# A change to a kernel

A Trainium2 kernel in raw Bass. Each change is traced through the code before it is run; then its result is given, and at the end why.

## The inputs

From the reference program:

~~~python
kernel_name = 'mk_conv_seq_d2_conv_nhwc384_r2_1a9451'
~~~

The reference program's inputs, by name, type and shape:

~~~text
x: float32 [8, 32, 32, 192]
L0_conv_w1: float32 [32, 17, 8, 24, 24, 2]
L0_conv_b1: float32 [32, 17, 8, 24, 2]
L0_conv_norm1_w: float32 [192]
L0_conv_norm1_b: float32 [192]
L0_conv_norm2_w: float32 [192]
L0_conv_norm2_b: float32 [192]
L0_conv_mlp_w1: float32 [192, 768]
L0_conv_mlp_b1: float32 [768]
L0_conv_mlp_w2: float32 [768, 192]
L0_conv_mlp_b2: float32 [192]
L1_conv_norm1_scale: float32 [192]
L1_conv_norm1_bias: float32 [192]
L1_conv_Wu: float32 [192, 192]
L1_conv_bu: float32 [192]
L1_conv_Wg: float32 [192, 192]
L1_conv_bg: float32 [192]
L1_conv_A: float32 [192, 192]
L1_conv_norm2_scale: float32 [192]
L1_conv_norm2_bias: float32 [192]
L1_conv_mlp_w1: float32 [192, 768]
L1_conv_mlp_b1: float32 [768]
L1_conv_mlp_w2: float32 [768, 192]
L1_conv_mlp_b2: float32 [192]
~~~

## The kernel

This version passes the check below. Parts that the changes do not touch are left out, as marked.

~~~python
import itertools
from contextlib import ExitStack
import numpy as np
import concourse.bass as bass
from concourse import mybir
F32 = mybir.dt.float32
F32R = mybir.dt.float32r
ALU = mybir.AluOpType
ACT = mybir.ActivationFunctionType
P = 128
B, H, W, C = 8, 32, 32, 192
WF = W // 2 + 1
NB, BS = 8, 24
HID = 4 * C
TOK = B * H * W
NT = TOK // P
TPB = NT // B
HH = P // W
HALF = C // 2
NH = NB // 2
NG = WF // 2
GT = 4
# ... lines 23 to 25 left out
MT = HID // P
C1 = C - P
STEPS = 8
RING = 4
EPS0, EPS1 = 1e-5, 1e-6
def dft_tables():
    h = np.arange(H)
    th = 2 * np.pi * np.outer(h, h) / H
    co, si = np.cos(th) / np.sqrt(H), np.sin(th) / np.sqrt(H)
    fw, iw = np.zeros((W, W)), np.zeros((W, W))
    for k in range(W // 2):
        fw[:, 2 * k] = co[:, k]
        iw[2 * k, :] = co[k] * (1 if k == 0 else 2)
        if k:
            fw[:, 2 * k + 1] = -si[:, k]
            iw[2 * k + 1, :] = -2 * si[k]
    fw[:, 1], iw[1, :] = co[:, W // 2], co[W // 2]
# ... lines 43 to 69 stand in the diff
        s[HALF + n, 1, n] = 1
    s = s.reshape(HALF + NH, -1)
    s[0:HALF, 0:NH] = np.kron(np.eye(NH), np.ones((BS, 1)))
    return s.astype(np.float32)
def passed(eng, sem, value):
    if not isinstance(value, int) or value > 0:
        eng.wait_ge(sem, value)
def words(tile_):
    return itertools.cycle([tile_[:, k:k + 1] for k in range(tile_.shape[1])])
def held(nc, dve, scratch, sem, value):
    passed(dve, sem, value)
# ... lines 81 to 88 left out
class Shared:
    def __init__(self, nc, ctx, t):
        sb = lambda name, shape, dt=F32: ctx.enter_context(nc.sbuf_tensor(name, shape, dt))
        self.nc, self.t = nc, t
        self.X = sb("X", [P, NT, C])
        self.mv = sb("mv", [P, NT, 2])
        self.ident = sb("ident", [P, P])
        self.inv_w = sb("inv_w", [P, P])
        self.tables = sb("tables", [P, 3])
        self.sem = lambda name: ctx.enter_context(nc.semaphore(name))
        self.columns = {}
# ... lines 100 to 115 left out
    def load_vectors(self, eng):
        t, n = self.t, 0
        loads = [(self.ident[:, :], t["ident"]), (self.inv_w[:, :], t["inv_w"])]
        for name, tile_ in self.columns.items():
            col = lambda a, b: t[name][a:b].rearrange("(c o) -> c o", o=1)
# ... lines 121 to 129 left out
        sb = lambda name, shape, dt=F32: ctx.enter_context(self.nc.sbuf_tensor(name, shape, dt))
# ... lines 131 to 147 left out
    def scan_loads(self):
# ... lines 149 to 152 left out
        loads += [(raw[:, A01_LOWER.start:A01_UPPER.stop], ws["A"][0:P, P:C])]
        for rows, order, diagonal in ((slice(0, C1), "UG", 0), (slice(C1, P), "GU", 1)):
            at = A11.start + C1 * diagonal
            loads += [(raw[rows, at:at + C1], ws["A"][P:C, P:C])]
            loads += [(raw[rows, UG11[diagonal].start + C1 * n:UG11[diagonal].start + C1 * (n + 1)], ws[k][P:C, P:C])
                      for n, k in enumerate(order)]
        loads += [(raw[:, UG01[0].start + C1 * n:UG01[0].start + C1 * (n + 1)], ws[k][0:P, P:C])
                  for n, k in enumerate("UGU")]
        return loads
    def scan_splits(self):
        cuts = [slice(0, SCAN_W // 2), slice(SCAN_W // 2, SCAN_W)]
        return [(self.raw[:, cut], self.wh[:, cut], self.wl[:, cut]) for cut in cuts]
W00, W10 = ({w: slice(2 * P * n + P * k, 2 * P * n + P * (k + 1)) for n, w in enumerate("UGA")} for k in range(2))
A01_UPPER, A01_LOWER = slice(6 * P, 7 * P), slice(6 * P + C1, 7 * P + C1)
A11 = slice(7 * P + C1, 8 * P + C1)
UG01 = [slice(8 * P + C1 * (k + 1), 9 * P + C1 * (k + 1)) for k in range(2)]
UG11 = [slice((9 + k) * P + 2 * C1, (10 + k) * P + 2 * C1) for k in range(2)]
SCAN_W = UG11[1].stop
def build(nc, t, out):
    with ExitStack() as ctx:
        sh = Shared(nc, ctx, t)
        F1 = nc.dram_tensor("rows_spectrum", [P, TPB, B * C], F32, kind="Internal").ap()
# ... lines 175 to 177 left out
        mlp(nc, t, sh, "L0_conv_", "norm2_w", "norm2_b", ACT.Gelu, EPS0, sh.XS, None)
        gated_scan(nc, t, sh)
        mlp(nc, t, sh, "L1_conv_", "norm2_scale", "norm2_bias", ACT.Gelu_apprx_tanh, EPS1, None, out)
def fourier(nc, t, sh, XS, F1):
    X = sh.X
    with ExitStack() as ctx:
        def sb(name, shape, dt=F32):
            return ctx.enter_context(nc.sbuf_tensor(name, shape, dt))
# ... lines 186 to 194 stand in the diff
        gm = sb("gm", [HALF, 2, NH])
        ngm = sb("ngm", [HALF, 2, NH])
        dc = sb("dc", [HALF, 2, NH])
        st = sb("st", [P, TPB, 6])
        mvb = [sb(f"mvb{s}", [P, TPB, 2]) for s in range(2)]
        scratch = words(sb("scratch", [P, 16]))
        sd, rs, shift = ([sb(f"{n}{s}", [P, TPB]) for s in range(2)] for n in ("sd", "rs", "shift"))
        XT = 3
        slab = [XS[:, B * k:B * (k + 1), :] for k in range(XT + 4)]
        xt, xn, d1 = slab[0:XT], slab[XT:XT + 2], slab[XT + 2:XT + 4]
        Wt = [X[0:HALF + NH, NT // RING * r:NT // RING * (r + 1), :].rearrange("p a c -> p (a c)").rearrange(
            "p (k h o r) -> p k h o r", k=2, h=H, o=BS) for r in range(RING)]
        spectrum = [sb("spectrum0", [P, 3 * NH * B * 2 * H]), sh.spectrum]
        S = [spectrum[k][0:HALF + NH, :].rearrange("p (a n b f) -> p a n b f", a=3, n=NH, b=B) for k in range(2)]
        d2 = [sb(f"d2{k}", [P, B, C]) for k in range(2)]
        Y = [sb(f"Y{k}", [P, NH * B, 2, H // 2]) for k in range(2)]
        Z = [sb(f"Z{k}", [P, B, 2, NH, H]) for k in range(2)]
        Zn = sb("Zn", [P, B, NH, H])
        d3 = [sb(f"d3{k}", [P, B * C]) for k in range(2)]
        ps = ctx.enter_context(nc.psum_tensor("psF", [P, 8, 512], F32))
# ... lines 215 to 221 left out
        w_in = [sem(f"w_in{r}") for r in range(RING)]
        hdft, spread_v, spread_a, shifted = sem("hdft"), sem("spread_v"), sem("spread_a"), sem("shifted")
        mixed, relu, turned, inv_done, d3_v, d3_a = (sem(n) for n in ("mixed", "relu", "turned", "inv_done", "d3_v", "d3_a"))
        x_v = t["x"].rearrange("b (t hh) w c -> t (hh w) b c", hh=HH)
        f1_r = F1.rearrange("(g j) t x -> g (j t) x", g=NG)
        w_v = t["L0_conv_w1"].rearrange("h k (s n) i o r -> s k (n i) h (o r)", s=2)
        b_v = t["L0_conv_b1"].rearrange("h k (s n) o r -> s k n h (o r)", s=2)
        units = [(0, 0), (0, 1), None] + [(g, s) for g in range(1, NG) for s in range(2)]
        UNITS, STEP = len(units), 8
        last_of = [2] + [2 * g + 2 for g in range(1, NG)]
        def operations(u, engine):
# ... lines 233 to 242 stand in the diff
            eng.dma_start(XS[g:P:NG, B * k:B * (k + 1), :].rearrange("p b c -> p (b c)"),
                          d3[g % 2][k:P:TPB, :]).then_inc(sh.last_in[k] if g == NG - 1 else sh.rows_in[g % 2], 16)
        block = ctx.enter_context(nc.Block())
        @block.sync
        def _(sp):
            sp.dma_start(fwd_w[:, :], t["fwd_w"]).then_inc(row_table, 16)
            with nc.allow_non_contiguous_dma(reason="vectors as columns"):
                for s in range(2):
                    for dst, name in ((gamma, "L0_conv_norm1_w"), (beta, "L0_conv_norm1_b")):
                        sp.dma_start(dst[:, s:s + 1], t[name].rearrange("(s c o) -> s c o", s=2, o=1)[s]).then_inc(columns_in, 16)
                sp.dma_start(mask[:, :], t["block_ones"][0:HALF, 0:NH]).then_inc(columns_in, 16)
            for k in range(2):
                sp.dma_start(spectrum[k][HALF:HALF + NH, :], t["block_ones"][HALF:HALF + NH, :]).then_inc(ones_in, 16)
            def load_piece(u, i):
                r, k, rows = u % RING, i % 2, slice(H // 4 * (i // 2), H // 4 * (i // 2 + 1))
                s, at = (k, WF - 1) if units[u] is None else (units[u][1], 2 * units[u][0] + k)
                into = Wt[r][:, k].rearrange("p h o r -> p h (o r)")
                sp.dma_start(into[0:HALF, rows], w_v[s, at][:, rows]).then_inc(w_in[r], 16)
                if i < 2:
                    sp.dma_start(into[HALF:HALF + NH], b_v[s, at]).then_inc(w_in[r], 16)
            for i in range(STEP):
                sp.wait_ge(d1_done, 2 * TPB + 2 * i)
                load_piece(0, i)
            sp.wait_ge(d2_in[1], 16)
            for i in range(STEP):
                load_piece(1, i)
            for u in range(2, UNITS):
                for i in range(STEP):
                    sp.wait_ge(mixed, STEP * (u - 2) + i + 1)
                    load_piece(u, i)
            def again(u, half):
                r = u % RING
                sp.dma_start(X[:, B * (2 * r + half):B * (2 * r + half + 1), :], x_v[2 * r + half]).then_inc(sh.x_back[r], 16)
            for n, (u, half) in enumerate(itertools.product((UNITS - 4, UNITS - 3), range(2))):
                sp.wait_ge(mixed, STEP * (UNITS - 2) + 2 * n + 1)
                again(u, half)
# ... lines 279 to 286 stand in the diff
        def _(pool):
            def load(k):
                if k >= XT:
                    pool.wait_ge(normed, TPB // 2 * (k - XT + 1))
                    pool.wait_ge(normed_a, TPB // 2 * (k - XT + 1))
                pool.dma_start(xt[k % XT], x_v[k]).then_inc(x_in[k % XT], 16)
            for k in range(XT):
                load(k)
            for k in range(TPB):
                if k + XT < TPB:
                    load(k + XT)
                pool.wait_ge(d1_done, 4 * (k + 1))
# ... lines 299 to 306 stand in the diff
        @block.scalar
        def _(act):
            act.dma_start(fwd_h[:, :], t["fwd_h"]).then_inc(consts, 16)
            act.dma_start(fwd_h0[:, :], t["fwd_h0"]).then_inc(consts, 16)
            act.dma_start(inv_h[:, :], t["inv_h"]).then_inc(consts, 16)
            def root(k):
                act.wait_ge(eps_in, k + 1)
                nc.scalar.activation(sd[k % 2][:, :], mvb[k % 2][:, :, 1], ACT.Sqrt).then_inc(rooted, 1)
            def normalise(k):
                s = k % 2
                act.wait_ge(recip, 2 * k + 2)
                passed(act, rows_done, 4 * (k - 1))
                for b in range(B // 2, B):
                    nc.scalar.activation(xn[s][:, b, :], xt[k % XT][:, b, :], ACT.Identity, bias=shift[s][:, b:b + 1],
                                         scale=rs[s][:, b:b + 1]).then_inc(normed_a, 1)
            def rows_out(k):
                s = k % 2
                for q in range(4):
                    act.wait_ge(rows_done, 4 * k + q + 1)
                    if q == 0:
                        passed(act, f1_out[s], 16 * (k // 2))
                    nc.scalar.activation(d1[s][:, 2 * q:2 * q + 2, :],
                                         ps[:, 4 * s + q, 0:2 * C].rearrange("p (t c) -> p t c", t=2),
                                         ACT.Copy).then_inc(d1_done, 1)
# ... lines 331 to 334 left out
                    root(k + 1)
                rows_out(k)
            def spectrum_rows(g):
                act.dma_start(d2[g % 2][:, :, :].rearrange("p b c -> p (b c)"), f1_r[g]).then_inc(d2_in[g % 2], 16)
            for s in range(2):
                act.wait_ge(f1_out[s], 16 * TPB // 2)
            for g in range(2):
# ... lines 342 to 348 stand in the diff
                for cut, of in slots(u):
                    for part, n in itertools.product(range(3), range(NH)):
                        scale = (ngm if part == 0 else gm)[:, of, n:n + 1]
                        nc.scalar.activation(S[u % 2][0:HALF, part, n, B // 2:, cut], v[:, int(part != 1), :, cut], ACT.Copy,
                                             scale=scale).then_inc(spread_a, 1)
            def rectify(u):
                if u >= 2:
                    act.wait_ge(turned, u - 1)
                for q in range(2):
                    act.wait_ge(mixed, STEP * u + STEP // 2 * (q + 1))
                    nc.scalar.activation(
# ... lines 360 to 370 stand in the diff
                rectify(u)
                if u + 2 < UNITS:
                    spread(u + 2)
                    for g in range(NG - 2):
                        if u + 2 == last_of[g]:
                            spectrum_rows(g + 2)
                for g in range(NG):
                    if u == last_of[g] + 1:
                        inverse_out(g, 0)
                    elif u == last_of[g] + 2:
# ... lines 381 to 388 stand in the diff
        def _(dve):
            nc.vector.memset(ps[:, 0:4, :].rearrange("p q x -> p (q x)"), 0.0).then_inc(cleared, 1)
            def measure(k):
                s = k % 2
                dve.wait_ge(x_in[k % XT], 16 * (k // XT + 1))
                held(nc, dve, scratch, aggr, TPB * k)
                for b in range(B):
                    nc.vector.bn_stats(st[:, b, :], xt[k % XT][:, b, :]).then_inc(stats, 1)
                passed(dve, normed, TPB // 2 * (k - 1))
                held(nc, dve, scratch, normed_a, TPB // 2 * (k - 1))
                held(nc, dve, scratch, stats, TPB * (k + 1))
                for b in range(B):
# ... lines 401 to 403 left out
            def scales(k):
# ... lines 405 to 408 left out
                nc.vector.scalar_tensor_tensor(shift[s][:, :], mvb[s][:, :, 0], -1.0, rs[s][:, :], ALU.mult,
                                               ALU.mult).then_inc(recip, 1)
            def normalise(k):
                s = k % 2
                passed(dve, rows_done, 4 * (k - 1))
                for b in range(B // 2):
                    nc.vector.tensor_scalar(xn[s][:, b, :], xt[k % XT][:, b, :], mvb[s][:, b, 0:1], rs[s][:, b:b + 1],
                                            ALU.subtract, ALU.mult).then_inc(normed, 1)
# ... lines 417 to 421 left out
                normalise(k)
            dve.wait_ge(columns_in, 16 * 5)
            for s in range(2):
                nc.vector.tensor_scalar(gm[:, s, :], mask[:, :], gamma[:, s:s + 1], None, ALU.mult).then_inc(masked, 1)
                nc.vector.tensor_scalar(dc[:, s, :], mask[:, :], beta[:, s:s + 1], float(np.sqrt(H * W)), ALU.mult,
                                        ALU.mult).then_inc(masked, 1)
            dve.wait_ge(masked, 4)
# ... lines 429 to 435 stand in the diff
                for cut, of in slots(u):
                    for part, n in itertools.product(range(3), range(NH)):
                        scale = (ngm if part == 0 else gm)[:, of, n:n + 1]
                        nc.vector.tensor_scalar(S[u % 2][0:HALF, part, n, 0:B // 2, cut], v[:, int(part != 1), :, cut], scale,
                                                None, ALU.mult).then_inc(spread_v, 1)
                if u < 2:
                    dve.wait_ge(spread_v, spread_by["v"][u] - NH)
                    dve.wait_ge(spread_a, spread_by["a"][u])
                    for n in range(NH):
                        nc.vector.tensor_scalar(S[u][0:HALF, 1, n, :, 0], S[u][0:HALF, 1, n, :, 0], dc[:, u, n:n + 1],
                                                None, ALU.add).then_inc(spread_v, 1)
            def turn(u):
                dve.wait_ge(relu, 2 * (u + 1))
                if units[u] is None:
# ... lines 450 to 465 stand in the diff
                turn(u)
                if u + 2 < UNITS:
                    spread(u + 2)
                for g in range(NG):
                    if u == last_of[g] + 1:
                        inverse_out(g, 0)
                    elif u == last_of[g] + 2:
                        inverse_out(g, 1)
            for half in range(2):
                inverse_out(NG - 1, half)
        @block.tensor
        def _(pe):
            pe.wait_ge(row_table, 16)
            pe.wait_ge(cleared, 1)
            for k in range(TPB):
                s = k % 2
                for q in range(4):
                    pe.wait_ge(normed if q < 2 else normed_a, TPB // 2 * k + 2 * (q % 2) + 2)
                    if q == 0:
                        passed(pe, d1_done, 4 * (k - 1))
                    pe.matmul(ps[:, 4 * s + q, 0:2 * C], fwd_w[:, :],
                              xn[s][:, 2 * q:2 * q + 2, :].rearrange("p t c -> p (t c)"),
                              start=True, stop=True).then_inc(rows_done, 1)
            def spread_done(u):
                pe.wait_ge(spread_v, spread_by["v"][u])
                pe.wait_ge(spread_a, spread_by["a"][u])
            def columns(u):
                g = 0 if units[u] is None else units[u][0]
                pe.wait_ge(d2_in[g % 2], 16 * (g // 2 + 1))
# ... lines 495 to 511 stand in the diff
                spread_done(u)
                if u == 0:
                    pe.wait_ge(ones_in, 32)
                for hl in range(H // 2):
                    q, col = hl // 8, 2 * NH * B * (hl % 8)
                    if hl % 8 == 0 and u >= 2:
                        pe.wait_ge(relu, 2 * (u - 2) + q + 1)
                    for part in range(2):
                        for j in range(4):
                            k, h = j // 2, H // 2 * (j % 2) + hl
                            mm = pe.matmul(ps[H * j:H * j + BS, 2 * (u % 2) + q, col:col + 2 * NH * B],
                                           Wt[r][:, k, h, :, part],
                                           S[u % 2][:, 1 - part:3 - part, :, :, k * H + h].rearrange("p a n b -> p (a n b)"),
                                           start=(part == 0), stop=(part == 1), skip_group_check=True)
                    if hl % 2 == 1:
                        mm.then_inc(mixed, 1)
            def inverse(g, half):
# ... lines 529 to 547 stand in the diff
            columns(1)
            for u in range(UNITS):
                products(u)
                if u + 2 < UNITS:
                    columns(u + 2)
                for g in range(NG):
                    if u == last_of[g] + 1:
                        inverse(g, 0)
                    elif u == last_of[g] + 2:
                        inverse(g, 1)
            for half in range(2):
                inverse(NG - 1, half)
def inverse_rows(nc, t, sh, XS):
    mv = sh.mv
    with ExitStack() as ctx:
        def sb(name, shape, dt=F32):
            return ctx.enter_context(nc.sbuf_tensor(name, shape, dt))
        def sem(name):
            return ctx.enter_context(nc.semaphore(name))
        inv_w = sh.inv_w
# ... lines 568 to 571 left out
        ps = ctx.enter_context(nc.psum_tensor("psI", [P, 8, 512], F32))
# ... lines 573 to 575 left out
        x_v = t["x"].rearrange("b (t hh) w c -> t (hh w) b c", hh=HH)
        block = ctx.enter_context(nc.Block())
        @block.sync
        def _(sp):
            for k in range(TPB):
                sp.wait_ge(sh.last_in[k], 16)
            for r in (0, RING - 1):
                for k in (2 * r, 2 * r + 1):
                    sp.dma_start(sh.X[:, B * k:B * (k + 1), :], x_v[k]).then_inc(sh.x_back[r], 16)
        @block.tensor
        def _(pe):
            for s in range(2):
                pe.wait_ge(sh.rows_in[s], 16 * TPB * (NG // 2 - s))
            for k in range(TPB):
                pe.wait_ge(sh.last_in[k], 16)
                passed(pe, xs_done, 4 * (k - 1))
                for q in range(4):
                    at = B * k + 2 * q
# ... lines 594 to 597 left out
        def _(act):
            def slab(k):
                for q in range(4):
                    at = B * k + 2 * q
                    act.wait_ge(rows_done, 4 * k + q + 1)
                    nc.scalar.activation(XS[:, at:at + 2, :],
                                         ps[:, 4 * (k % 2) + q, 0:2 * C].rearrange("p (t c) -> p t c", t=2),
                                         ACT.Copy).then_inc(xs_done, 1)
# ... lines 606 to 612 left out
        def _(dve):
            def image(b):
# ... lines 615 to 624 left out
                nc.vector.tensor_scalar(mv[:, bass.ds(b * TPB, TPB), :], mvb[:, :, :], 1.0, None,
                                        ALU.mult).then_inc(filed, 1)
# ... lines 627 to 632 left out
def high_parts(scalar, act, splits, loaded, count, done):
    act.wait_ge(loaded, count)
    for raw, hi, lo in splits:
        scalar.activation(hi, raw, ACT.Copy).then_inc(done, 1)
# ... lines 637 to 640 left out
def mlp(nc, t, sh, pre, wname, bname, gelu, eps, XS, out):
# ... lines 642 to 646 left out
    with ExitStack() as ctx:
        def sb(name, shape, dt=F32):
            return ctx.enter_context(nc.sbuf_tensor(pre + name, shape, dt))
        def sem(name):
            return ctx.enter_context(nc.semaphore(pre + name))
# ... lines 652 to 658 left out
        part = sb("part", [P, 2, C])
# ... lines 660 to 662 left out
        LT = GT
# ... lines 664 to 669 left out
        ps = ctx.enter_context(nc.psum_tensor(pre + "ps", [P, 8, 512], F32))
        TB, RB, AB = 0, 2, 4
# ... lines 672 to 679 left out
        block = ctx.enter_context(nc.Block())
        @block.sync
        def _(sp):
            if loads:
                sp.wait_ge(zeroed, 2)
                for dst, src in loads:
                    sp.dma_start(dst, src).then_inc(loaded, 16)
            if out is not None:
                o_v = out.rearrange("b (t hh) w c -> t (hh w) b c", hh=HH)
                def store(n, tiles):
                    sp.wait_ge(x_done, n + tiles)
                    sp.dma_start(o_v[n // B][:, n % B:n % B + tiles, :], X[:, n:n + tiles, :]).then_inc(stored, 16)
# ... lines 692 to 695 left out
                sp.wait_ge(stored, 16 * (N - 1 + GT))
        @block.gpsimd
        def _(pool):
# ... lines 699 to 701 left out
            def group(i):
                if XS is None:
                    pool.wait_ge(normed, GT * (i + 1))
                for k in range(GT):
                    nc.gpsimd.tensor_tensor(X[:, GT * i + k, :], X[:, GT * i + k, :], b2[:, :],
                                            ALU.add).then_inc(biased if XS is None else based, 1)
# ... lines 708 to 719 left out
        def _(act):
# ... lines 721 to 725 left out
            def channels(i):
                for k in range(2):
                    act.wait_ge(tposed, 2 * i + k + 1)
                    passed(act, t_lo, 2 * (i - 1) + k + 1)
                    nc.scalar.activation(y[:, k, :], ps[:, TB + k, :], ACT.Identity, bias=bet[:, k:k + 1],
                                         scale=gam[:, k:k + 1]).then_inc(y_done, 1)
                for k, dst in enumerate((thi, tst)):
                    act.wait_ge(y_done, 2 * i + k + 1)
                    passed(act, fc1, MT * i)
                    nc.scalar.activation(dst[:, :], y[:, k, :], ACT.Copy).then_inc(t_hi, 1)
# ... lines 736 to 741 left out
            def high(i, m):
# ... lines 743 to 746 left out
                nc.scalar.activation(hhi[:, m, :], hf[:, m % 3, :], ACT.Copy).then_inc(h_hi, 1)
# ... lines 748 to 762 left out
        def _(dve):
# ... lines 764 to 771 left out
            def measure_source(n):
                at = late + LT * n
                for k in range(LT):
                    if k == 0:
                        held(nc, dve, scratch, aggr_x, LT * n)
                    nc.vector.bn_stats(st_x[:, k, :], SRC[:, at + k, :]).then_inc(stats_x, 1)
# ... lines 778 to 782 left out
                nc.vector.tensor_scalar(mv[:, bass.ds(at, LT), :], mv_x[:, :, :], 1.0, None, ALU.mult).then_inc(filed_x, 1)
# ... lines 784 to 802 left out
            def output(i, k):
# ... lines 804 to 807 left out
                nc.vector.tensor_tensor(part[:, k % 2, :], ps[:, AB + k, 0:C], X[:, n, :], ALU.add).then_inc(parted, 1)
# ... lines 809 to 818 left out
            def collect(i):
                if out is None:
# ... lines 821 to 825 left out
                    nc.vector.tensor_scalar(mv[:, bass.ds(GT * i, GT), :], mvb[:, :, :], 1.0, None,
                                            ALU.mult).then_inc(filed, 1)
# ... lines 828 to 859 left out
        def _(pe):
            def turn(i):
                for k in range(2):
                    passed(pe, y_done, 2 * (i - 1) + k + 1)
                    for j in range(GT):
# ... lines 865 to 869 left out
                        mm = pe.transpose(ps[:, TB + k, P * j:P * j + P], src, ident[:, :])
                    mm.then_inc(tposed, 1)
            def first(i):
                for m in range(MT):
                    n = MT * i + m
                    cut = slice(P * m, P * m + P)
# ... lines 876 to 880 left out
                    for q, (w, x) in enumerate(terms):
                        if m == 0 and q == 2:
                            pe.wait_ge(t_lo, 2 * i + 2)
                        mm = pe.matmul(ps[:, RB + m % 2, :], w, x[:, :], start=(q == 0), stop=(q == 4))
                    mm.then_inc(fc1, 1)
            def second(i, by_tile=False):
                passed(pe, x_done, GT * i)
                order = [(m, k) for m in range(MT) for k in range(GT)]
# ... lines 889 to 891 left out
                for m, k in order:
                    if k == 0:
                        pe.wait_ge(h_lo, MT * i + m + 1)
                    cut = slice(P * k, P * k + P)
                    full = (hhi[:, m, cut], w2hl[:, m].rearrange("p a c -> p (a c)"), ps[:, AB + k, 0:2 * C])
                    low = (hlo[:, m, cut], w2hl[:, m, 0, :], ps[:, AB + k, C:2 * C])
                    for n, (x, w, o) in enumerate((full, low) if m == 0 else (low, full)):
                        mm = pe.matmul(o, x, w, start=(m == 0 and n == 0), stop=(m == MT - 1 and n == 1),
                                       skip_group_check=True)
                    if m == MT - 1:
                        mm.then_inc(fc2, 1)
# ... lines 903 to 910 left out
def gated_scan(nc, t, sh):
# ... lines 912 to 914 left out
    with ExitStack() as ctx:
        def sb(name, shape, dt=F32):
            return ctx.enter_context(nc.sbuf_tensor("sc_" + name, shape, dt))
        def sem(name):
            return ctx.enter_context(nc.semaphore("sc_" + name))
        NP = NT // (4 * GT)
# ... lines 921 to 932 left out
        ps = ctx.enter_context(nc.psum_tensor("sc_ps", [P, 8, 512], F32))
# ... lines 934 to 942 left out
        ROUNDS = [("back", 0, 0), ("back", 0, 1), ("back", 0, 2), ("turn", 1, 0), ("turn", 1, 1), ("back", 0, 3),
# ... lines 944 to 949 left out
        TILES = (2, 0, 1)
# ... lines 951 to 960 left out
        block = ctx.enter_context(nc.Block())
        @block.sync
        def _(sp):
            for dst, src in loads:
                sp.dma_start(dst, src).then_inc(loaded, 16)
# ... lines 966 to 968 left out
        def _(pool):
# ... lines 970 to 974 left out
            def low(i, c, s):
                q = Q[c]
                for j in (2, 1):
                    pool.wait_ge(q["h_hi"], HL * i + 3 * s + place[j])
                    pool.wait_ge(q["mm"], MM * i + 3 * (s + 2))
# ... lines 980 to 992 left out
        def _(act):
# ... lines 994 to 1006 left out
            def channels(m, c, tiles=range(3)):
                for j in tiles:
                    act.wait_ge(tposed, 3 * m + j + 1)
                    passed(act, y_lo, 3 * m + j - 1)
                    nc.scalar.activation(y[:, (3 * c + j) % 2, :], ps[:, bank_of["turn", c, j], :], ACT.Identity,
                                         bias=bet[:, column(j)], scale=gam[:, column(j)]).then_inc(y_done, 1)
                    act.wait_ge(y_done, 3 * m + j + 1)
                    nc.scalar.activation(ych[c][:, j, :], y[:, (3 * c + j) % 2, :], ACT.Copy).then_inc(y_hi, 1)
            def branch(i, c, w):
                q = Q[c]
                lower, upper = slice(0, C1), slice(C1, P)
                u, g = (prod[c], bu, ACT.Identity), (gate[c], bg, ACT.Sigmoid)
                dst, bias, func = u if w == "U" else g
                base, done = (0, "u_out") if w == "U" else (3, "g_out")
                act.wait_ge(q["mm"], MM * i + base + place[2])
                to = lower if w == "U" else upper
                for (third, by, fn), fr in ((u, to), (g, upper if w == "U" else lower)):
                    ins = nc.scalar.activation(third[to, 2, :], ps[fr, 3 * c + 2, :], fn, bias=by[fr, column(2)])
                ins.then_inc(q[done], 1)
                for j in range(2):
                    act.wait_ge(q["mm"], MM * i + base + place[j])
                    nc.scalar.activation(dst[:, j, :], ps[:, 3 * c + j, :], func,
                                         bias=bias[:, column(j)]).then_inc(q[done], 1)
            def high(i, c, s):
                q = Q[c]
                for j in TILES:
                    if s == 0:
                        act.wait_ge(q["fixed"], 3 * i + place[j])
                        nc.scalar.activation(hi[c][:, j, :], nfix[c][:, j, :], ACT.Copy,
                                             scale=-1.0).then_inc(q["h_hi"], 1)
                    else:
                        act.wait_ge(q["h_done"], HL * i + 3 * (s - 1) + place[j])
                        if j == 2:
                            act.wait_ge(q["mm"], MM * i + 3 * (s + 2))
                        nc.scalar.activation(hi[c][:, j, :], value(c, s)[:, j, :], ACT.Copy).then_inc(q["h_hi"], 1)
# ... lines 1042 to 1066 left out
        def _(dve):
# ... lines 1068 to 1071 left out
            nc.vector.scalar_tensor_tensor(shift[:, :], mv[:, :, 0], -1.0, rs[:, :], ALU.mult,
                                           ALU.mult).then_inc(recip, 1)
            def fix(i, c):
                q = Q[c]
                for j in TILES:
                    dve.wait_ge(q["u_out"], 3 * i + place[j])
                    dve.wait_ge(q["g_out"], 3 * i + place[j])
                    nc.vector.scalar_tensor_tensor(nfix[c][:, j, :], gate[c][:, j, :], 1.0, prod[c][:, j, :],
                                                   ALU.subtract, ALU.mult).then_inc(q["fixed"], 1)
                for j in TILES:
                    dve.wait_ge(q["h_hi"], HL * i + place[j])
                    nc.vector.scalar_tensor_tensor(lo[c][:, j, :], nfix[c][:, j, :], -1.0, hi[c][:, j, :].bitcast(F32),
                                                   ALU.mult, ALU.subtract).then_inc(q["h_lo"], 1)
            def step(i, c, s):
                q = Q[c]
                for j in TILES:
                    dve.wait_ge(q["mm"], MM * i + 3 * (s + 1) + place[j])
# ... lines 1089 to 1095 left out
                    step_product.then_inc(q["mult"], 1)
                    dve.wait_ge(q["mult"], 9 * i + 3 * SUMMED.index(s) + place[j])
# ... lines 1098 to 1107 left out
            def add_back(i, c, k, bank):
# ... lines 1109 to 1111 left out
                for a, b, part in ((0, P, v[:, 0:2 * P]), (P, C, v[:, 2 * P:])):
                    dst = X[:, bass.ds(m * ST, ST), a:b].rearrange("p (h j) c -> p h j c", h=2)[:, :, k]
                    nc.vector.tensor_tensor(dst, dst, part.rearrange("p (h c) -> p h c", h=2), ALU.add).then_inc(x_done, 1)
# ... lines 1115 to 1119 left out
            def collect(i):
# ... lines 1121 to 1125 left out
                nc.vector.tensor_scalar(mv[:, bass.ds(i * 2 * ST, 2 * ST), :], mvb[:, :, :], 1.0, None,
                                        ALU.mult).then_inc(filed, 1)
            def pair(i):
                back = not (isinstance(i, int) and i == 0)
                last = isinstance(i, int) and i == NP - 1
# ... lines 1131 to 1167 left out
        def _(pe):
            def turn(m, c, j):
                for k in range(GT):
# ... lines 1171 to 1178 left out
                    mm = pe.transpose(ps[:, bank_of["turn", c, j], P * k:P * k + P], xn[:, k, P * j:P * j + P], ident[:, :])
                mm.then_inc(tposed, 1)
            def turn_back(i, c, k, bank):
                q = Q[c]
                for j in TILES:
                    if k == 0:
                        pe.wait_ge(q["h_done"], HL * i + 3 * (STEPS - 2) + place[j])
                    mm = pe.transpose(ps[:, bank, P * j:P * j + P], hid[c][:, j, P * k:P * k + P], ident[:, :])
                mm.then_inc(turned_back, 1)
            def bank_free(i, kind, c, j):
                n = ROUNDS.index((kind, c, j)) - 2
                at = i
                if n < 0:
                    n, at = n + len(ROUNDS), i - 1
# ... lines 1193 to 1204 left out
            def product(c, w, h, l, high_in, low_in, midway=None, third_free=None):
                def bank(b):
                    return ps[:, 3 * c + b, :]
                def term(out, ww, rows, cols, x, j, first=False, last=False):
                    return pe.matmul(out, ww[rows, cols], x[rows, j, :], start=first, stop=last, skip_group_check=True)
                every, lower, upper = slice(0, P), slice(0, C1), slice(C1, P)
                if w == "A":
                    from_last, from_first = (every, A11), {0: [A01_LOWER], 1: [A01_UPPER]}
                else:
                    half = 0 if w == "U" else 1
                    from_last = (every, UG11[half])
                    from_first = {half: [UG01[half]], 1 - half: []}
                order = TILES if w == "A" else (0, 1, 2)
                third = False
                for j in order:
                    high_in(j)
                    for ww in (wh, wl):
                        if j < 2:
                            term(bank(j), ww, every, W00[w], h, j, first=(ww is wh))
                    if third_free and (j == 2 or from_first[j]) and not third:
                        third_free()
                    for ww in (wh, wl):
                        if j == 2:
                            term(bank(2), ww, *from_last, h, 2, first=not third)
                            third = True
                        else:
                            for cols in from_first[j]:
                                term(bank(2), ww, every, cols, h, j, first=not third)
                                third = True
                if midway:
                    midway()
                for j in TILES:
                    low_in(j)
                    if j == 2:
                        term(bank(2), wh, *from_last, l, 2)
                        continue
                    term(bank(j), wh, every, W00[w], l, j)
                    for cols in from_first[j]:
                        mm = term(bank(2), wh, every, cols, l, j, last=(j == 1 or not from_first[1]))
                mm.then_inc(Q[c]["mm"], 1)
                for ww, x in ((wh, h), (wl, h), (wh, l)):
                    for j, rows in enumerate((lower, upper)):
                        mm = term(bank(j), ww, rows, W10[w], x, 2, last=(x is l))
                        if x is l:
                            mm.then_inc(Q[c]["mm"], 1)
# ... lines 1250 to 1264 left out
            def advance(i, c, s):
                q = Q[c]
                last = isinstance(i, int) and (i, c, s) == (NP - 1, 1, STEPS - 1)
# ... lines 1268 to 1318 left out
~~~

## The check

Each version is built for the chip and then run in the instruction-level simulator with its race detector on. The run must end, and the outputs must be finite and agree with the reference within bounds. A version can fail by a data race, a semaphore race, a deadlock, NaN or inf, wrong values, a read of memory that it has not written, or a refusal by the build. The simulator fills memory that was never written with NaN and refuses most reads of bytes that still belong to an earlier tile.

## Change 1, to the kernel above

~~~diff
--- before.py
+++ after.py
@@ -43,27 +43,27 @@
     eye = np.eye(HH)
     def order(shape, axes):
         return np.arange(P).reshape(shape).transpose(axes).reshape(-1)
-    fwd_w = np.kron(eye, fw)[:, order((HH, NG, 4), (1, 0, 2))]
-    inv_w = np.kron(eye, iw)[order((HH, NG, 4), (0, 2, 1))]
-    spread = order((4, TPB, HH), (2, 0, 1))
-    parts = order((2, 2, H), (1, 0, 2))
-    halves = order((2, 2, 2, H // 2), (0, 2, 1, 3))
+    fwd_w = np.kron(eye, fw)[:, order((HH, NG, 2, 2), (1, 2, 0, 3))]
+    inv_w = np.kron(eye, iw)[order((HH, NG, 2, 2), (2, 0, 3, 1))]
+    spread = np.arange(2 * H).reshape(2, TPB, HH).transpose(2, 0, 1).reshape(-1)
+    halves = np.arange(2 * H).reshape(2, 2, H // 2).transpose(1, 0, 2).reshape(-1)
     fc = np.block([[co, -si], [si, co]])
     ic = np.block([[co, si], [-si, co]])
     z = np.zeros((2 * H, 2 * H))
-    fwd_h = np.block([[fc, z], [z, fc]])
-    inv_h = np.block([[ic, z], [z, ic]])
-    first, nyquist = np.zeros((P, P)), np.zeros((P, 2 * H))
-    first[0:H, 0:2 * H] = fc[0:H]
-    first[2 * H:, 2 * H:] = fc
-    nyquist[H:2 * H] = fc[0:H]
-    fwd_h0 = np.concatenate([first[:, parts], nyquist], 1)[spread]
-    inv_0, inv_n = inv_h.copy(), np.zeros((2, P, P))
-    inv_0[:, H:2 * H] = 0
-    for s in range(2):
-        inv_n[s, 2 * H * s:2 * H * (s + 1), H:2 * H] = ic[:, 0:H]
-    inv_h = np.concatenate([m[halves][:, spread] for m in (inv_h, inv_0, inv_n[0], inv_n[1])], 1)
-    return [np.ascontiguousarray(a.astype(np.float32)) for a in (fwd_w, inv_w, fwd_h[spread][:, parts], fwd_h0, inv_h)]
+    real = fc.copy()
+    real[H:] = 0
+    nyquist = np.zeros((2 * H, 2 * H))
+    nyquist[H:] = fc[0:H]
+    fwd_h = np.concatenate([fc[spread], fc[spread]])
+    fwd_h0 = np.concatenate([np.concatenate([real[spread], fc[spread]]), np.concatenate([nyquist[spread], z])], 1)
+    ib = ic[halves][:, spread]
+    real, last = ic.copy(), np.zeros((2 * H, 2 * H))
+    real[:, H:] = 0
+    last[:, H:] = ic[:, 0:H]
+    real, last = real[halves][:, spread], last[halves][:, spread]
+    first = np.block([[real, z], [z, ib]])
+    inv_h = np.concatenate([np.concatenate([ib, ib]), first, np.block([[last, z], [z, z]]), np.block([[z, z], [last, z]])], 1)
+    return [np.ascontiguousarray(a.astype(np.float32)) for a in (fwd_w, inv_w, fwd_h, fwd_h0, inv_h)]
 def block_ones():
     s = np.zeros((HALF + NH, 3, NH, B, 2 * H))
     for n in range(NH):
@@ -186,9 +186,9 @@
         def sem(name):
             return ctx.enter_context(nc.semaphore(name))
         fwd_w = sb("fwd_w", [P, P])
-        fwd_h = sb("fwd_h", [P, P])
-        fwd_h0 = sb("fwd_h0", [P, P + 2 * H])
-        inv_h = sb("inv_h", [P, 4 * P])
+        fwd_h = sb("fwd_h", [P, 2 * H])
+        fwd_h0 = sb("fwd_h0", [P, 4 * H])
+        inv_h = sb("inv_h", [P, 2 * H + 3 * P])
         gamma = sb("gamma", [HALF, 2])
         beta = sb("beta", [HALF, 2])
         mask = sb("mask", [HALF, NH])
@@ -233,10 +233,14 @@
             halves = 2 if units[u] is None else 1
             return 3 * NH * halves + (NH if u < 2 and engine == "v" else 0)
         spread_by = {e: list(itertools.accumulate(operations(u, e) for u in range(UNITS))) for e in "va"}
+        lower, upper = slice(0, 2 * H), slice(2 * H, P)
         def slots(u):
             if units[u] is None:
                 return [(slice(H * s, H * (s + 1)), s) for s in range(2)]
             return [(slice(0, 2 * H), units[u][1])]
+        def copies(g, half):
+            n = 2 * g + half + 1
+            return n if g == 0 else 2 * n - 2
         def col_bank(u):
             return 6 if u == 1 else 4
         def scatter(eng, g, k):
@@ -279,8 +283,8 @@
             for n, (dst, src) in enumerate(sh.mlp_loads("L0_conv_")):
                 sp.wait_ge(mixed, STEP * (UNITS - 1) + n + 1)
                 sp.dma_start(dst, src).then_inc(sh.raw_in, 16)
-            sp.wait_ge(d3_v, 2 * NG)
-            sp.wait_ge(d3_a, 2 * NG)
+            sp.wait_ge(d3_v, copies(NG - 1, 1))
+            sp.wait_ge(d3_a, copies(NG - 1, 1))
             for k in (0, 3, 6):
                 scatter(sp, NG - 1, k)
         @block.gpsimd
@@ -299,8 +303,8 @@
                 pool.dma_start(F1[:, k, :], d1[k % 2].rearrange("p b c -> p (b c)")).then_inc(f1_out[k % 2], 16)
             n_vectors = sh.load_vectors(pool)
             for g in range(NG):
-                pool.wait_ge(d3_v, 2 * (g + 1))
-                pool.wait_ge(d3_a, 2 * (g + 1))
+                pool.wait_ge(d3_v, copies(g, 1))
+                pool.wait_ge(d3_a, copies(g, 1))
                 for k in range(TPB) if g < NG - 1 else (1, 4, 7):
                     scatter(pool, g, k)
             pool.wait_ge(sh.vectors_in, 16 * n_vectors)
@@ -342,7 +346,7 @@
                 spectrum_rows(g)
             act.wait_ge(masked, 5)
             def spread(u):
-                act.wait_ge(hdft, u + 1)
+                act.wait_ge(hdft, 2 * (u + 1))
                 if u >= 2:
                     act.wait_ge(mixed, STEP * (u - 1))
                 v = ps[0:HALF, col_bank(u) + 1, :].rearrange("p (b r f) -> p r b f", b=B // 2, r=2)
@@ -360,11 +364,13 @@
                         Y[u % 2][:, :, :, 8 * q:8 * q + 8].rearrange("p m r h -> p h r m"),
                         ps[:, 2 * (u % 2) + q, :].rearrange("p (h r m) -> p h r m", h=8, r=2), ACT.Relu).then_inc(relu, 1)
             def inverse_out(g, half):
-                j = 2 * half + 1
-                act.wait_ge(inv_done, 4 * g + j + 1)
+                act.wait_ge(inv_done, 8 * g + 4 * (half + 1))
                 if g >= 2 and half == 0:
                     act.wait_ge(sh.rows_in[g % 2], 16 * TPB * (g // 2))
-                nc.scalar.activation(d3[g % 2][:, 384 * j:384 * j + 384], ps[:, 7, 0:384], ACT.Copy).then_inc(d3_a, 1)
+                for to, fr, j in [(slice(0, P), slice(0, P), 1)] if g == 0 else [(upper, lower, 0), (upper, upper, 1)]:
+                    at = NH * HALF * (2 * half + j)
+                    nc.scalar.activation(d3[g % 2][to, at:at + NH * HALF], ps[fr, 7, 0:NH * HALF],
+                                         ACT.Copy).then_inc(d3_a, 1)
             spread(0)
             spread(1)
             for u in range(UNITS):
@@ -381,8 +387,8 @@
                         inverse_out(g, 1)
             for half in range(2):
                 inverse_out(NG - 1, half)
-            act.wait_ge(d3_v, 2 * NG)
-            act.wait_ge(d3_a, 2 * NG)
+            act.wait_ge(d3_v, copies(NG - 1, 1))
+            act.wait_ge(d3_a, copies(NG - 1, 1))
             for k in (2, 5):
                 scatter(act, NG - 1, k)
         @block.vector
@@ -429,7 +435,7 @@
             nc.vector.tensor_scalar(ngm[:, :, :], gm[:, :, :], -1.0, None, ALU.mult).then_inc(masked, 1)
             dve.wait_ge(masked, 5)
             def spread(u):
-                dve.wait_ge(hdft, u + 1)
+                dve.wait_ge(hdft, 2 * (u + 1))
                 if u >= 2:
                     dve.wait_ge(mixed, STEP * (u - 1))
                 v = ps[0:HALF, col_bank(u), :].rearrange("p (b r f) -> p r b f", b=B // 2, r=2)
@@ -450,16 +456,17 @@
                     into = Zn[:, :, :, :]
                 else:
                     g, s = units[u]
-                    passed(dve, inv_done, 4 * (g - 1))
+                    passed(dve, inv_done, 8 * (g - 1))
                     into = Z[g % 2][:, :, s, :, :]
                 nc.vector.transpose(into.rearrange("p b n o -> p n b o"),
                                     Y[u % 2][:, :, :, :].rearrange("p m r h -> p m (r h)")).then_inc(turned, 1)
             def inverse_out(g, half):
-                j = 2 * half
-                dve.wait_ge(inv_done, 4 * g + j + 1)
+                dve.wait_ge(inv_done, 8 * g + 4 * (half + 1))
                 if g >= 2 and half == 0:
                     dve.wait_ge(sh.rows_in[g % 2], 16 * TPB * (g // 2))
-                nc.vector.tensor_copy(d3[g % 2][:, 384 * j:384 * j + 384], ps[:, 6, 0:384]).then_inc(d3_v, 1)
+                for to, fr, j in [(slice(0, P), slice(0, P), 0)] if g == 0 else [(lower, lower, 0), (lower, upper, 1)]:
+                    at = NH * HALF * (2 * half + j)
+                    nc.vector.tensor_copy(d3[g % 2][to, at:at + NH * HALF], ps[fr, 6, 0:NH * HALF]).then_inc(d3_v, 1)
             spread(0)
             spread(1)
             for u in range(UNITS):
@@ -495,17 +502,23 @@
                 if u >= 2:
                     spread_done(0 if u == 2 else u - 1)
                 at = col_bank(u)
-                for b in range(B):
-                    bank, col = at + b // 4, P * (b % 4)
-                    if units[u] is None:
-                        for s in range(2):
-                            out = ps[0:HALF, bank, col:col + P].rearrange("p (r f) -> p r f", r=2)[:, :, H * s:H * (s + 1)]
-                            mm = pe.matmul(out, d2[0][:, b, HALF * s:HALF * (s + 1)], fwd_h0[:, P:], start=True, stop=True)
-                    else:
-                        s = units[u][1]
-                        mm = pe.matmul(ps[0:HALF, bank, col:col + P], d2[g % 2][:, b, HALF * s:HALF * (s + 1)],
-                                       fwd_h0[:, 0:P] if g == 0 else fwd_h[:, :], start=True, stop=True)
-                mm.then_inc(hdft, 1)
+                if units[u] is None:
+                    for b, s in itertools.product(range(B), range(2)):
+                        out = ps[0:HALF, at + b // 4, P * (b % 4):P * (b % 4 + 1)].rearrange("p (r f) -> p r f", r=2)
+                        mm = pe.matmul(out[:, :, H * s:H * (s + 1)], d2[0][:, b, HALF * s:HALF * (s + 1)],
+                                       fwd_h0[:, 2 * H:], start=True, stop=True)
+                    mm.then_inc(hdft, 2)
+                    return
+                table, s = fwd_h0 if g == 0 else fwd_h, units[u][1]
+                for turn in range(2):
+                    for b in range(B // 2):
+                        for k in (0, 1) if turn == 0 else (1, 0):
+                            n, rows = (k + turn) % 2, (lower, upper)[k]
+                            out = ps[0:HALF, at + n, P * b:P * (b + 1)].rearrange("p (r k h) -> p k r h", r=2, k=2)[:, k]
+                            mm = pe.matmul(out, d2[g % 2][rows, B // 2 * n + b, HALF * s:HALF * (s + 1)],
+                                           table[rows, 0:2 * H], start=True, stop=True)
+                            if turn and b == B // 2 - 1:
+                                mm.then_inc(hdft, 1)
             def products(u):
                 r = u % RING
                 pe.wait_ge(w_in[r], 16 * (STEP + 2) * (u // RING + 1))
@@ -529,19 +542,26 @@
                 if half == 0:
                     pe.wait_ge(turned, last_of[g] + 1)
                 z = Z[g % 2][:, :, :, :, 0:BS].rearrange("p b s n o -> p (b s n) o")
+                if g or half:
+                    before = copies(g, half - 1) if half else copies(g - 1, 1)
+                    pe.wait_ge(d3_v, before)
+                    pe.wait_ge(d3_a, before)
+                if g:
+                    for j, k in itertools.product(range(2), range(2)):
+                        rows, cols = (lower, upper)[k], (lower, upper)[j]
+                        at = 4 * NH * (2 * half + j)
+                        pe.matmul(ps[cols, 6 + k, 0:NH * HALF], inv_h[rows, 0:2 * H], z[rows, at:at + 4 * NH],
+                                  start=True, stop=True, skip_group_check=True).then_inc(inv_done, 1)
+                    return
                 for j in (2 * half, 2 * half + 1):
-                    if g or j >= 2:
-                        done = 4 * g + j - 2
-                        pe.wait_ge(d3_v if j % 2 == 0 else d3_a, done // 2 + 1)
-                    out = ps[:, 6 + j % 2, 0:2 * C]
-                    mm = pe.matmul(out, inv_h[:, P if g == 0 else 0:2 * P if g == 0 else P], z[:, 4 * NH * j:4 * NH * (j + 1)],
-                                   start=True, stop=(g > 0), skip_group_check=True)
-                    if g == 0:
-                        for s in range(2):
-                            mm = pe.matmul(out.rearrange("p (b s c) -> p b s c", b=2, s=2)[:, :, s],
-                                           inv_h[:, (2 + s) * P:(3 + s) * P], Zn[:, 2 * j:2 * j + 2, :, 0:BS],
-                                           start=False, stop=True, skip_group_check=True)
-                    mm.then_inc(inv_done, 1)
+                    out = ps[:, 6 + j % 2, 0:NH * HALF]
+                    pe.matmul(out, inv_h[:, 2 * H:2 * H + P], z[:, 4 * NH * j:4 * NH * (j + 1)], start=True, stop=False,
+                              skip_group_check=True)
+                    for s in range(2):
+                        at = 2 * H + P * (s + 1)
+                        mm = pe.matmul(out.rearrange("p (b s c) -> p b s c", b=2, s=2)[:, :, s], inv_h[:, at:at + P],
+                                       Zn[:, 2 * j:2 * j + 2, :, 0:BS], start=False, stop=True, skip_group_check=True)
+                    mm.then_inc(inv_done, 2)
             pe.wait_ge(d1_done, 4 * TPB)
             pe.wait_ge(consts, 16 * 3)
             columns(0)
~~~

### Trace

1. Hunks in order.
- `dft_tables`: column and row orders of `fwd_w`/`inv_w`, and smaller `fwd_h`, `fwd_h0`, `inv_h`.
- `sb` shapes: `fwd_h` [128,64], `fwd_h0` [128,128], `inv_h` [128,448].
- New `lower`, `upper`, `copies`.
- sync, gpsimd and scalar tails: waits on `d3_v`/`d3_a` now use `copies`.
- `spread` on both engines waits `hdft` at 2(u+1).
- `inverse_out` on both engines: wait 8g+4(half+1), copies split by partition half, banks 6 and 7.
- `turn`: `inv_done` at 8(g-1).
- `columns`: 64-row matmuls into banks at, at+1.
- `inverse`: 64x64 matmuls for g>0, with new waits.

2. Forward row order. `order((HH, NG, 2, 2), (1, 2, 0, 3))` gives output rows (g,k,hh,r). `f1_r` is `"(g j) t x -> g (j t) x"` with j=16, so a d2 partition is 64k+16hh+8r+t. Is the lower half exactly frequency k=0? Yes. The new `spread` permutes (r,t,hh) to (hh,r,t) and names row 32r+4t+hh, which is (r,h). `fc[spread]` therefore has the right rows and plain (r,f) columns.

3. The g=0 tables. k=0 carries DC in r=0 and Nyquist in r=1. `real[H:] = 0` keeps only the DC row's response, and `nyquist[H:] = fc[0:H]` takes row r=1. The upper block of the second table is `z`, 64x64. Widths are 64+64=128, which matches `4 * H`. The None unit reads `fwd_h0[:, 2 * H:]`, 64 columns over 128 rows, which is the Nyquist table. The other g=0 units read `table[rows, 0:2 * H]`. Correct.

4. `columns` output layout. `"p (r k h) -> p k r h"` at index k yields [96,2,32], with k at stride 32 inside r. The old `parts` order was also (r,k,f), and `slots` still takes all 64 of f. The image index is `B // 2 * n + b` in bank at+n, column 128b. Over both turns (k,n) takes (0,0),(1,1),(1,0),(0,1), so every bank, image and k pair is written once. Each matmul has start and stop, so cleared bits lose nothing.

5. Can two row tiles write one bank together? The Trainium skill's PSUM page says different row tiles must not access one bank at the same time. In turn 0, lower rows go to bank at and upper rows to at+1. The turn 0 tail is A (lower, at) then B (upper, at+1); turn 1 opens with C (upper, at) then D (lower, at+1). C shares B's rows, so it streams behind B, and A started before B with the same length. D is issued after C, hence behind B. The `(1, 0)` order creates this spacing. Afterwards at takes only upper rows and at+1 only lower rows. Neighbouring PE work uses full or 100 rows, or other banks: `products` uses banks 0-3 and `inverse` uses 6-7.

6. `hdft` counts. The last b of turn 1 increments once for k=1 and once for k=0, so 2 per unit; the None unit gives `then_inc(hdft, 2)`. Unit 0 ends at 2, unit 1 at 4, unit 2 at 6, unit 16 at 34. The waits are 2(u+1), the same values, and need the last write of both row tiles. Is an increment of 2 from a compute instruction legal? The skill's summary says compute semaphores by 1, the printed lines show no other such increment, and no page shows a build refusal for 2. This stays a residual doubt.

7. Reuse of banks 4/5 and of d2. `spread_done(u - 1)` precedes `columns(u)` for u>2 as before. `spectrum_rows(g+2)` follows ACT's `spread(last_of[g])`, whose `hdft` wait covers every matmul of that g. Ordered.

8. Inverse tables. Z partitions after the 32x32 transposes are (k,q,r,h16), because `products` places j=2k+q at partition 32j. `halves` per k maps (r,q,16) to (q,r,16), which matches. The output order (hh,r,t) per k comes from `[:, spread]`. In `first`, `real[:, H:] = 0` clears k=0, r=1; `last` fills those columns from rows of half s in the blocks for s=0 and s=1. Widths are 64+3*128=448, and slices 64:192, 192:320, 320:448 fit.

9. `inverse` for g>0. The order is (j,k)=(0,0),(0,1),(1,0),(1,1). Row half k goes to bank 6+k and chunk j to output partitions 64j. A bank sees one row tile only. The start flags of j=0 and j=1 act on different quadrants. z[rows, at:at+16] is [64,16,24], so N=384 and fits a bank. DVE copies bank 6, lower to lower and upper to lower, at columns 384(2half+j). ACT copies bank 7 into the upper half the same way. d3 partition (k,hh,r,t) receives chunk 2half+j: correct. The partition shifts start at 0 or 64, as `third[to, 2, :]` from `ps[fr, ...]` does on ACT; PSUM is the source and fp32 SBUF the target. Each copy has one tensor input, and it is in PSUM, so the Vector quadrant hang cannot arise.

10. Scatter. `XS[g:P:NG]` from `d3[k:P:TPB]` gives XS partition 8(k,hh,r)+g. `order(..., (2, 0, 3, 1))` puts `inv_w` rows in (k,hh,r,g). They agree.

11. Counts by hand. `copies(0,0)`=1, (0,1)=2, (1,0)=4, (1,1)=6, (7,1)=30. Each engine makes 1 copy per half at g=0 and 2 later: 2+4*7=30. `inv_done`: g=0 gives 2 per j, 4 per half; g>0 gives four singles per half. The wait 8g+4(half+1) ends at 64, matching 8 groups. `turn` for group g needs group g-2 read, a count of 8(g-1): g=2 waits 8, g=7 waits 48. Right.

12. Banks 6/7 and progress. `inverse(0,0)` has no copy wait, and its predecessor in these banks is unit 1's spectrum; `products(1)` already waited `spread_done(1)` on the PE. `inverse(0,1)` at u=4 waits 1 on both; DVE and ACT give it after u=3 work that needs only `products(3)`, `columns(5)` and `inverse(0,0)`, all earlier on the PE. `inverse(1,0)` at u=5 waits 2, given in iteration 4. At the end `inverse(7,0)` waits 26 and `copies(6,1)` is 26, issued at u=16. No cycle. Both engines retain the `rows_in` wait before overwriting d3, so the scatter's reads are ordered. Space falls, since the tables shrink.

13. Weighing. Layouts, counts and bank ownership close. The riskiest new access is C's upper-row write into bank at after A's lower-row write, closed by `for k in (0, 1) if turn == 0 else (1, 0)`. Remaining doubts are the increment of 2 and how strictly the checker treats row tiles. The forecast is that the version passes.

Verdict before the run: it passes the check (chance of passing: 83 in 100).

### Result

The version failed with a data race.

~~~text
PsumBankConflict: PSUM bank conflict (core 0): PE WRITE(psF) and the earlier PE WRITE(psF) both use PSUM bank 4, partitions 0-31, and nothing orders them: the earlier instruction is PE instruction #39 and engine PE is only synchronized with PE instructions through #32. PSUM collision: two Tensor Engine matmuls from different row tiles (stationary operands at SBUF partitions 0 and 64, tiling mode 64x128) write the same PSUM bank quadrant (partitions 0-95 and 0-95) without ordering. The PE array runs different row tiles of one tiling mode concurrently; on trn2 this is NRT error 1004 (PSUM_COLLISION) at 4 or more fp32 columns per matmul and silently wrong sums at 1-2 columns.
Prior Instruction I-1782 :  PE Matmult out=[dt.float32@psF_set+2432:[[4096, 96], [64, 2], [1, 32]]] in=[dt.float32@fwd_h0_set:[[128, 64], [1, 64]], dt.float32@d20_set+576:[[1536, 64], [1, 96]]] start_tensor_calc=True stop_tensor_calc=True tile_size=(64, 128) tile_position=(0, 0) 
Current Instruction I-1784 :  PE Matmult out=[dt.float32@psF_set+2080:[[4096, 96], [64, 2], [1, 32]]] in=[dt.float32@fwd_h0_set+8192:[[128, 64], [1, 64]], dt.float32@d20_set+98304:[[1536, 64], [1, 96]]] start_tensor_calc=True stop_tensor_calc=True tile_size=(64, 128) tile_position=(64, 0) 
~~~

## Trying a fix

The message names two matmuls of `columns(0)`. I-1782 writes psF+2432, bank 4 column 384: turn 0, b=3, k=0, stationary rows from partition 0. I-1784 writes psF+2080, bank 4 column 32: turn 1, b=0, k=1, rows from partition 64. The line `for k in (0, 1) if turn == 0 else (1, 0):` only arranges issue order; no PE wait separates them, and the array runs different row tiles concurrently. The next pair meets the same way in bank 5. A repair here can make PE wait for both row tiles of turn 0 before turn 1. A semaphore of its own leaves the `hdft` counts alone. Units 0 and 1 need 2 and 4; the None unit adds none, so unit u from 3 on needs 2u. `inverse` for g>0 keeps one row tile per bank.

~~~diff
--- before.py
+++ after.py
@@ -222,4 +222,5 @@
         w_in = [sem(f"w_in{r}") for r in range(RING)]
         hdft, spread_v, spread_a, shifted = sem("hdft"), sem("spread_v"), sem("spread_a"), sem("shifted")
+        crossed = sem("crossed")
         mixed, relu, turned, inv_done, d3_v, d3_a = (sem(n) for n in ("mixed", "relu", "turned", "inv_done", "d3_v", "d3_a"))
         x_v = t["x"].rearrange("b (t hh) w c -> t (hh w) b c", hh=HH)
@@ -512,4 +513,6 @@
                 table, s = fwd_h0 if g == 0 else fwd_h, units[u][1]
                 for turn in range(2):
+                    if turn:
+                        pe.wait_ge(crossed, 2 * (u + (u < 2)))
                     for b in range(B // 2):
                         for k in (0, 1) if turn == 0 else (1, 0):
@@ -518,6 +521,6 @@
                             mm = pe.matmul(out, d2[g % 2][rows, B // 2 * n + b, HALF * s:HALF * (s + 1)],
                                            table[rows, 0:2 * H], start=True, stop=True)
-                            if turn and b == B // 2 - 1:
-                                mm.then_inc(hdft, 1)
+                            if b == B // 2 - 1:
+                                mm.then_inc(hdft if turn else crossed, 1)
             def products(u):
                 r = u % RING
~~~

Both last matmuls of turn 0 raise `crossed`, and PE waits for both before any matmul of turn 1, so neither bank has two row tiles in flight. The increments come before the wait on PE itself, hence no deadlock, and no other engine's count moves. The new risks are one more semaphore and a wrong count; counted by hand, unit 3 waits 6 and unit 16 waits 32. A second fault in the row-tiled `inverse` or the reordered tables could still be hidden. Chance of passing: 84 in 100.

The patched version passed the check.

The run confirms that the wait on `crossed` between the turns ends the race, and with it the pair in bank 5; the patched version was not run on a chip. The patch cures the fault, keeping the row tiles and every `hdft` count. It gives up the overlap of the row tiles at the turn boundary. The bank choice `n = (k + turn) % 2` is another place, but both `spread` functions would then have to change their reads.

## Why change 1 failed

The rule that decides the case is on the Trainium skill's PSUM page: different row tiles may not access one PSUM bank at the same time, and software must synchronise them. Before the change each of these matmuls took all 128 rows of `d2`, so no second row tile existed.

The hazard is a chip hazard: the message puts error 1004 on trn2 at 4 or more fp32 columns per matmul, and these matmuls have 64. Whether this pair really overlaps, with one matmul between, is not run.

The trace in hindsight. Step 5 failed. It had this pair as A and C and the right rule, then closed it with "C shares B's rows, so it streams behind B, and A started before B with the same length". That is a timing estimate. It orders C behind B, while A belongs to the other row tile. Equal length and earlier issue were taken as completion before C's writes, although the rule asks software for synchronisation.

Step 5's claim for D behind B rests on the same spacing, although D and B are themselves different row tiles in bank at+1. Step 13 then named the loop order as the closing line, which it is not, and left how strictly the checker treats row tiles as a doubt.

The counts in steps 6 and 11 hold on recount. The increment of 2 doubted in step 6 is not what the message reports. Step 6 was also wrong that the printed lines show no other such increment: the g=0 branch of `inverse` has `mm.then_inc(inv_done, 2)`, which step 11 itself counts, and the patched version keeps both and passes.

To carry over. When a change splits full-height matmuls into row tiles, list for each PSUM bank and quadrant which row tiles write it. Where two of one tiling mode do, require a semaphore wait or an explicit drain between them, or separate banks or quadrants, and accept neither issue order nor one matmul of spacing.
